# A change to a kernel

A Trainium2 kernel in raw Bass. Each change is traced through the code before it is run; then its result is given, and at the end why.

## The inputs

The reference program's inputs, by name, type and shape:

~~~text
x: float32 [128, 64, 128]
ctx_1024: float32 [128, 64, 128]
mask_1x1xSxS2_if1: int32 [1, 1, 64, 64]
mask_BxS2_if1: int32 [128, 64]
g_xattn: float32 [4]
g_ffn: float32 [4]
L0_xattn_Wq: float32 [128, 128]
L0_xattn_Wk: float32 [128, 128]
L0_xattn_Wv: float32 [128, 128]
L0_xattn_Wp: float32 [128, 128]
L0_xattn_bp: float32 [128]
L0_ffn_ln_gamma: float32 [128]
L0_ffn_ln_beta: float32 [128]
L0_ffn_router_w: float32 [8, 128]
L0_ffn_gate_up_w: float32 [8, 768, 128]
L0_ffn_down_w: float32 [8, 128, 384]
L0_ffn_shared_gate_up_w: float32 [256, 128]
L0_ffn_shared_down_w: float32 [128, 128]
L1_xattn_Wq: float32 [128, 128]
L1_xattn_bq: float32 [128]
L1_xattn_Wk: float32 [128, 128]
L1_xattn_bk: float32 [128]
L1_xattn_Wv: float32 [128, 128]
L1_xattn_bv: float32 [128]
L1_xattn_Wo: float32 [128, 128]
L1_xattn_bo: float32 [128]
L1_ffn_gate_w: float32 [8, 128]
L1_ffn_gate_b: float32 [8]
L1_ffn_rms_w: float32 [8]
L1_ffn_w1: float32 [8, 128, 256]
L1_ffn_b1: float32 [8, 256]
L1_ffn_w2: float32 [8, 256, 128]
L1_ffn_b2: float32 [8, 128]
L2_xattn_w_q: float32 [128, 128]
L2_xattn_w_k: float32 [128, 128]
L2_xattn_w_v: float32 [128, 128]
L2_xattn_w_o: float32 [128, 128]
L2_ffn_weight: float32 [128, 128]
L2_ffn_bias: float32 [128]
L3_xattn_Wq: float32 [16, 128, 8]
L3_xattn_bq: float32 [16, 8]
L3_xattn_Wk: float32 [16, 128, 8]
L3_xattn_bk: float32 [16, 8]
L3_xattn_Wv: float32 [16, 128, 8]
L3_xattn_bv: float32 [16, 8]
L3_xattn_Wo: float32 [128, 128]
L3_xattn_bo: float32 [128]
L3_ffn_router_w: float32 [8, 128]
L3_ffn_w1: float32 [8, 512, 128]
L3_ffn_b1: float32 [8, 512]
L3_ffn_w2: float32 [8, 128, 512]
L3_ffn_b2: float32 [8, 128]
~~~

## The kernel

This version passes the check below. Parts that the changes do not touch are left out, as marked.

~~~python
from contextlib import ExitStack
import numpy as np
import concourse.bass as bass
from concourse import mybir
F32 = mybir.dt.float32
F16 = mybir.dt.float16
BF16 = mybir.dt.bfloat16
F8 = mybir.dt.float8e4
I32 = mybir.dt.int32
ALU = mybir.AluOpType
ACT = mybir.ActivationFunctionType
AX = mybir.AxisListType.X
P = 128
BATCH, SEQ, D = 128, 64, 128
H, DH = 16, 8
TOK = BATCH * SEQ
TILES = TOK // P
LT = 4
CW = LT * P
CHUNKS = TILES // LT
NP = CHUNKS + 1
# ... lines 22 to 24 left out
PAIRS = H // 2
E = 8
EPS = 1e-5
NEG = 1e30
ATTN_SCALE = 1.0 / float(np.sqrt(np.float32(DH)))
GROUPS = {1: [2 * E]}
K0 = 4
# ... lines 32 to 36 left out
ATT = [0, 1, 3, 5]
FFP = {1: 2, 2: 4}
# ... lines 39 to 41 left out
SLOT = 256
NB = 2 * TOK // SLOT + E
XROWS = E * REGION + SLOT
YROWS = NB * SLOT
# ... lines 46 to 48 left out
WBUF = 3
def program(nc, a, out):
    xg = nc.dram_tensor("xg", (XROWS, D), F32, kind="Internal").ap()
    yg = nc.dram_tensor("yg", (YROWS, D), F32, kind="Internal").ap()
    with ExitStack() as ctx:
        def sb(name, shape, dt=F32):
            return ctx.enter_context(nc.sbuf_tensor(name, shape, dt))
# ... lines 56 to 58 left out
        def sem(name):
            sems[name] = ctx.enter_context(nc.semaphore(name))
            return sems[name]
# ... lines 62 to 77 left out
        ctxT = sb("ctxT", [P, 2, CW])
# ... lines 79 to 87 left out
        zeros = sb("zeros", [P, 2, D])
        gbo = sb("gbo", [P, D])
        aT = sb("aT", [P, CW])
        rden = sb("rden", [P, CW])
# ... lines 92 to 103 left out
        ve = sb("ve", [P, LT])
        rstd = sb("rstd", [P, LT])
# ... lines 106 to 113 stand in the diff
        rw = sb("rw", [P, 3, E])
        rbc = sb("rbc", [P, 4, E])
# ... lines 116 to 118 left out
        xin = sb("xin", [P, WBUF, 2, D])
        ysb = sb("ysb", [P, WBUF, 2, D])
# ... lines 121 to 145 left out
        psS = psum("psS", 1024)
        psT = psum("psT", 1024)
        psO = psum("psO", 512)
        psY = psum("psY", 512)
        psX = psum("psX", 512)
        psQ = psum("psQ", 512)
# ... lines 152 to 158 stand in the diff
        xt_ps, xt_sb = map(sem, ("xt_ps", "xt_sb"))
# ... lines 160 to 165 stand in the diff
        for n in (1,):
            FF[n] = {k: sem(f"{k}{n}") for k in ("up_ps", "act_ok", "dn_ps", "g_done", "r_ps", "r_seq", "r_act", "r_exp")}
        MO = {}
# ... lines 169 to 179 stand in the diff
        zero_done, pad_done = map(sem, ("zero_done", "pad_done"))
        q8_ok, q16_ok, f_ps, f16_ok, fb_ok, x_f = map(sem, ("q8_ok", "q16_ok", "f_ps", "f16_ok", "fb_ok", "x_f"))
        CREDITED = [pt_ok, s_sub, t_ps, pv_ps, at_sb, y_ps, x_up, s_ps,
                    f_ps, f16_ok, fb_ok, q16_ok, x_f]
        for n in FF:
            CREDITED += [FF[n][k] for k in ("dn_ps", "g_done", "act_ok", "up_ps")]
        def val(i, u, per, plus):
            return per * u + plus if i is None else i * (2 * per) + (per * u + plus)
        def barrier(e, n):
            e.drain().then_inc(phase_done, 1)
            e.wait_ge(phase_done, 5 * (n + 1))
        def xs(i, u, t, n=1):
# ... lines 192 to 197 stand in the diff
            else:
                e.wait_ge(q_ev, val(i, u, QUSES[lay], qbase(lay) + 2))
        def qbase(lay):
            return NP * sum(QUSES[:lay]) + (lay + 1 if lay else 0)
# ... lines 202 to 207 left out
        def _(sp):
            nconst = [0]
            def load(dst, src, s=const_in, **kw):
                sp.dma_start(dst, src, **kw).then_inc(s, 16)
                nconst[0] += s is const_in
# ... lines 213 to 219 left out
            load(b2[:, :], a["b2"])
            load(rw[:, :, :], a["rw"])
            load(rbc[:, :, :], a["rbc"].broadcast_to([P, 4, E]))
            load(bias2[:, :], a["L2_bias"].broadcast_to([P, D]))
            load(wqs[:, 0, :], a["L2_w"])
            load(tri[:, :], a["tri"])
# ... lines 226 to 232 stand in the diff
                load(w_att[:, 0:6 if lay == 0 else 4, :], a[f"watt{lay}"], watt_in)
                def load_ffn():
                    load(w_ffn[:, 0:a[f"wffn{lay}"].shape[1]], a[f"wffn{lay}"], wffn_in, max_dma_last_dim=8192)
# ... lines 236 to 245 stand in the diff
                        sp.wait_ge(kt_ok, val(i, u, 1, 1))
                    else:
                        sp.wait_ge(q_ev, val(i, u, QUSES[lay], qbase(lay) + 1))
                    for h in range(H):
                        sp.dma_start(kexp[DH * h:DH * h + DH, b, h % PAIRS, :], kT[DH * h:DH * h + DH, :]).then_inc(kexp_in, 16)
                def masks(i, u):
                    at = slice(u * LT, u * LT + LT) if i is None else bass.ds(sp.snap(i * (2 * LT) + u * LT), LT)
# ... lines 253 to 261 stand in the diff
                spread_k(None, 0)
# ... lines 263 to 281 stand in the diff
                for x in range(E):
                    row = sp.value_load(padrow[0:1, x:x + 1], min_val=0, max_val=E * REGION - SLOT)
                    sp.dma_start(xg[bass.ds(row, SLOT), :].rearrange("(t p) d -> p t d", p=P),
                                 zeros[:, :, :]).then_inc(pad_done, 16)
                sp.wait_ge(pad_done, 16 * E * (1 + lay // 3))
                sp.wait_ge(m["sc_done"], 16 * 2 * TILES)
                def rows_in(j):
                    b = j % WBUF
                    if j >= WBUF:
                        sp.wait_ge(m["t_ps"], j - WBUF + 1)
                    row = sp.value_load(table[0:1, j, 0:1], min_val=0, max_val=E * REGION)
                    sp.dma_start(xin[:, b, :, :], xg[bass.ds(row, SLOT), :].rearrange("(t p) d -> p t d", p=P))                        .then_inc(m[f"xl{b}"], 16)
                def weights_in(j):
                    b = j % WBUF
                    if j >= WBUF:
                        sp.wait_ge(m["dn_ps"], j - WBUF + 1)
                        if lay == 3:
# ... lines 299 to 317 stand in the diff
                    sp.wait_ge(MO[3]["c_ok"], u + 1)
                    sp.dma_start(out_t[:, u * LT:(u + 1) * LT, :],
                                 x_sb[:, u * CW:(u + 1) * CW].rearrange("p (t d) -> p t d", d=D)).then_inc(out_done, 16)
                sp.wait_ge(out_done, 16 * CHUNKS)
# ... lines 322 to 339 left out
        def _(pool):
            e = pool
            for s in CREDITED:
                e.sem_inc(s, K0)
# ... lines 344 to 367 left out
            def ln(ph, i, u):
                n = val(i, u, 1, ph * NP + 1)
                e.wait_ge(ln_mv, n)
                e.tensor_tensor(ve[:, :], mv[:, :, 1], eps[:, :], ALU.add).then_inc(ln_eps, 1)
                e.wait_ge(ln_eps, n)
                e.tensor_tensor(rstd[:, :], ve[:, :], mhalf[:, :], ALU.pow).then_inc(ln_rstd, 1)
# ... lines 374 to 380 left out
            def rope_k(i, u):
                rope(i, u, 0, v3(kT[:, :], 8), cosk[:, :].rearrange("p (a b) -> p a b", a=1).broadcast_to([P, 8, SEQ]),
                     sink[:, :].rearrange("p (a b) -> p a b", a=1).broadcast_to([P, 8, SEQ]), kt_ok, 0)
            def rope_v(i, u):
                rot = v3(kv_rot[:, :], 8)
                e.wait_ge(q_ev, val(i, u, 5, 4))
                e.tensor_tensor(v3(v32[:, :], 8), v3(v32[:, :], 8),
                                cosv[:, :].rearrange("p (a b) -> p a b", a=1).broadcast_to([P, 8, SEQ]), ALU.mult).then_inc(rope1, 1)
                e.tensor_tensor(rot, rot, sinv[:, :].rearrange("p (a b) -> p a b", a=1).broadcast_to([P, 8, SEQ]), ALU.mult)\
                    .then_inc(rope1, 1)
                e.wait_ge(rope1, val(i, u, 4, 4))
                if i is not None or u >= 2:
                    e.wait_ge(pv_ps, val(i, u - 1, LT, K0))
                for par in range(2):
                    rows_ = slice(64 * par, 64 * par + 64)
# ... lines 396 to 401 stand in the diff
                e.wait_ge(ln_xn, val(i, u, 1, ATT[lay] * NP + 1))
                e.tensor_tensor(v3(xs(i, u, 0, LT), LT), v3(xs(i, u, 0, LT), LT),
                                gbo[:, :].rearrange("p (a d) -> p a d", a=1).broadcast_to([P, LT, D]), ALU.add).then_inc(x_b, 1)
            def gather(lay, u):
                m = MO[lay]
                if u >= 2:
                    e.wait_ge(m["c_ok"], u - 1)
                for c in range(2):
                    for t in range(LT):
                        e.indirect_dma_start(
                            out=gio[:, u % 2, c * LT + t, :], out_offset=None, in_=yg,
                            in_offset=bass.IndirectOffsetOnAxis(
                                ap=posi[:, u // 2, c, (u % 2) * LT + t:(u % 2) * LT + t + 1], axis=0),
                            bounds_check=YROWS - 1).then_inc(m[f"gi{u % 2}"], 16)
            def attention(lay):
                if lay == 0:
                    rope_k(None, 0)
                if lay == 1:
                    gather(0, 0)
                    gather(0, 1)
                ln(ATT[lay], None, 0)
# ... lines 423 to 444 stand in the diff
                    e.wait_ge(zero_done, 16)
                def norm(g):
# ... lines 447 to 455 left out
                    e.tensor_tensor(mrstd[:, g % 2, :], mrstd[:, g % 2, :],
                                    mhalf[:, 0:1].broadcast_to([P, GT]), ALU.pow).then_inc(m["rstd"], 1)
# ... lines 458 to 476 left out
            def feed_forward(lay):
                ln(FFP[lay], None, 0)
                if lay == 1:
                    route1(None, 0)
                with e.Fori(0, CHUNKS // 2) as i:
                    for u in range(2):
# ... lines 483 to 492 stand in the diff
            feed_forward(1)
            barrier(e, 4)
# ... lines 495 to 497 left out
            barrier(e, 6)
            attention(3)
# ... lines 500 to 505 stand in the diff
        @block.scalar
        def _(act):
            e = act
            e.wait_ge(init, N_INIT)
            e.wait_ge(const_in, 16 * N_CONST)
            e.dma_start(xg[E * REGION:, :].rearrange("(t p) d -> p t d", p=P),
                        zeros[:, :, :]).then_inc(zero_done, 16)
            e.activation(tg[:, :], tg[:, :], ACT.Tanh).then_inc(setup, 1)
            def xt(ph, i, u):
                n = val(i, u, 1, ph * NP + 1)
                e.wait_ge(xt_ps, n)
                if i is not None or u >= 2:
                    if ph in ATT:
                        lay = ATT.index(ph)
                        e.wait_ge(q_ps, val(i, u - 1, QUSES[lay], qbase(lay)))
                    else:
                        e.wait_ge(FF[1]["up_ps"], val(i, u - 1, sum(GROUPS[1]), K0))
                e.activation(xT[:, u % 2, :], psX[:, :], ACT.Copy).then_inc(xt_sb, 1)
# ... lines 524 to 528 left out
            def k_out(lay, i, u):
                n0 = lay * NK
                if i is not None or u + n0 > 0:
                    e.wait_ge(kexp_in, val(i, u, 16 * H, 16 * H * n0))
                if i is not None or u >= 2:
                    e.wait_ge(s_ps, val(i, u - 1, LT, K0 + lay * NS))
                kw = {} if lay in (0, 2) else {"bias": vec[:, (1 if lay == 1 else 4):(2 if lay == 1 else 5)]}
                q_use(lay, i, u, 0, kT[:, :], **kw)
                if lay == 0:
                    if i is not None or u > 0:
                        e.wait_ge(v_ok, val(i, u, 1, 0))
                    q_use(lay, i, u, 1, kv_rot[:, :])
            def v_out(lay, i, u):
                if lay == 0:
                    if i is not None or u > 0:
                        e.wait_ge(v_ok, val(i, u, 1, 0))
# ... lines 545 to 549 left out
                if i is not None or u >= 2:
                    e.wait_ge(pv_ps, val(i, u - 1, LT, K0 + lay * TILES))
                for par in range(2):
                    rows_ = slice(64 * par, 64 * par + 64)
# ... lines 554 to 556 left out
            def q_out(lay, i, u):
                if i is not None or u >= 2:
                    e.wait_ge(s_ps, val(i, u - 1, LT, K0 + lay * NS))
                kw = {} if lay in (0, 2) else {"bias": vec[:, (8 if lay == 1 else 9):(9 if lay == 1 else 10)]}
                q_use(lay, i, u, QUSES[lay] - 1, qT[:, u % 2, :], scale=ATTN_SCALE, **kw)
            def exps(lay, i, u, s):
                e.wait_ge(s_sub, val(i, u, LT, K0 + lay * NS + s + 1))
                e.activation(sc[:, s % 2], sc[:, s % 2], ACT.Exp).then_inc(p_ok, 1)
            def p_high(lay, i, u, s):
# ... lines 566 to 571 stand in the diff
                if lay != 0:
                    e.activation(kv_rot[:, 0:P], ident[:, :], ACT.Identity, bias=vec[:, (2 if lay == 1 else 5):(3 if lay == 1 else 6)],
                                 scale=0.0).then_inc(bv_ok, 1)
                e.wait_ge(gb_ps, lay - lay // 3 + 1)
                e.activation(gbo[:, :], psX[:, 0:D], ACT.Copy, scale=tg[:, lay:lay + 1]).then_inc(gb_ok, 1)
            def attention(lay):
                bias_out(lay)
                k_out(lay, None, 0)
                v_out(lay, None, 0)
# ... lines 581 to 604 stand in the diff
                e.wait_ge(f["r_seq"], val(i, u, RSTEPS[1], REXP[1][0]))
                e.activation(rt[:, 4, :], rt[:, 3, :], ACT.Exp, scale=2.0 * float(np.sqrt(E))).then_inc(f["r_exp"], 1)
            def feed_forward(lay):
                if lay == 2:
                    return
                ph = FFP[lay]
                f, nb = FF[lay], sum(GROUPS[lay])
                def block_act(i, u, hb):
                    n = u * nb + hb
                    e.wait_ge(f["up_ps"], val(i, u, nb, K0 + hb + 1))
                    e.wait_ge(f["dn_ps"], val(i, u, nb, K0 + hb - 3))
                    e.activation(hbuf[:, n % 4, :], psU[n % 4], ACT.Gelu, bias=b1[:, hb:hb + 1]).then_inc(f["act_ok"], 1)
# ... lines 617 to 626 left out
            def dispatch(lay):
                m = MO[lay]
                def turned(g, c):
                    n = 2 * g + c
                    e.wait_ge(m["xt_ps"], n + 1)
                    if lay == 0:
# ... lines 633 to 635 left out
                        e.activation(xT[:, c, :], psX[:, :], ACT.Identity, bias=vec[:, 7:8], scale=vec[:, 6:7])\
                            .then_inc(m["xt_sb"], 1)
                    else:
                        if n >= 2:
                            e.wait_ge(m["r_ps"], g)
                        e.activation(xT[:, c, :], psX[:, :], ACT.Copy).then_inc(m["xt_sb"], 1)
# ... lines 642 to 661 left out
            def experts(lay):
# ... lines 663 to 673 left out
                for j in range(NB):
# ... lines 675 to 682 left out
                    else:
                        e.wait_ge(m["wl%d" % (j % WBUF)], 16 * (j // WBUF + 1))
                        if j >= 2:
                            e.wait_ge(m["dn_ps"], j - 1)
                        for k in range(n):
                            if k % 2 == 0:
                                e.wait_ge(m["up_ps"], 2 * j + k // 2 + 1)
                            act = e.activation(mh[:, b, k * SLOT:(k + 1) * SLOT], psB[b][0][:, k * SLOT:(k + 1) * SLOT],
                                               ACT.Gelu_apprx_tanh, bias=wg[:, j % WBUF, 1024 + k:1025 + k])
                        act.then_inc(m["act_ok"], 1)
# ... lines 693 to 716 left out
        def _(pe):
            e = pe
            e.wait_ge(init, N_INIT)
            e.wait_ge(const_in, 16 * N_CONST)
# ... lines 721 to 728 stand in the diff
                    m = e.transpose(psX[:, t * P:(t + 1) * P], xn[:, t, :], ident[:, :])
                m.then_inc(xt_ps, 1)
            def q_free(lay, i, u, j):
                n0 = qbase(lay) + j
# ... lines 733 to 739 stand in the diff
            def v_proj(lay, i, u):
                for j, w in enumerate((2, 5) if lay == 0 else (2,)):
                    q_free(lay, i, u, j + (2 if lay == 0 else 1))
                    for t in range(2 * LT):
                        for par in range(2):
                            m = e.matmul(psQ[64 * par:64 * par + 64, t * SEQ:(t + 1) * SEQ], ctxT[:, u % 2, t * SEQ:(t + 1) * SEQ],
                                         w_att[:, w, 64 * par:64 * par + 64], start=True, stop=True)
                    m.then_inc(q_ps, 1)
            def q_proj(lay, i, u):
                e.wait_ge(xt_sb, val(i, u, 1, ATT[lay] * NP + 1))
                q_free(lay, i, u, QUSES[lay] - 1)
                e.matmul(psQ[:, :], w_att[:, 0, :], xT[:, u % 2, :], start=True, stop=True).then_inc(q_ps, 1)
            def scores(lay, i, u, s):
                b = u % 2
                if s == 0:
                    e.wait_ge(kexp_in, val(i, u, 16 * H, 16 * H * (lay * NK + 1)))
                    e.wait_ge(q_ev, val(i, u, QUSES[lay], qbase(lay) + QUSES[lay]))
                e.wait_ge(s_sub, val(i, u, LT, K0 + lay * NS + s))
                masked = lay in (1, 2)
# ... lines 759 to 770 stand in the diff
                        m = e.matmul(psS[64 * half:64 * half + 64, 512 * k:512 * k + 512], qT[64 * k:64 * k + 64, b, c:c + SEQ],
                                     kexp[64 * k:64 * k + 64, b, :, c:c + SEQ], start=not masked, stop=True)
                m.then_inc(s_ps, 1)
            def p_turn(lay, i, u, s):
                e.wait_ge(p_ok, val(i, u, LT, lay * NS + s + 1))
                e.wait_ge(pt_ok, val(i, u, LT, lay * NT + s + K0))
                for r in range(PAIRS):
                    m = e.transpose(psT[:, r * P:(r + 1) * P], sc[:, s % 2, 2 * r:2 * r + 2, :].rearrange("p a b -> p (a b)"), ident[:, :])
                m.then_inc(t_ps, 1)
            def weigh(lay, i, u, s):
                b = u % 2
                if s == 0:
                    v_ready(e, lay, i, u)
                    e.wait_ge(at_sb, val(i, u, 1, lay * CHUNKS + K0))
                e.wait_ge(pt_ok, val(i, u, LT, lay * NT + s + 1 + K0))
# ... lines 786 to 797 left out
                m.then_inc(pv_ps, 1)
            def bias_row(lay):
# ... lines 800 to 803 left out
                    e.matmul(psX[:, 0:D], kv_rot[:, 0:P], w_att[:, 3, :], start=True, stop=False)
                e.matmul(psX[:, 0:D], ones[0:1, :], rows[0:1, lay, :], start=(lay == 0), stop=True).then_inc(gb_ps, 1)
# ... lines 806 to 812 stand in the diff
            def attention(lay):
                e.wait_ge(watt_in, 16 * (lay + 1))
                bias_row(lay)
                k_proj(lay, None, 0)
                v_proj(lay, None, 0)
# ... lines 818 to 823 stand in the diff
                def turn(i, u):
# ... lines 825 to 845 stand in the diff
                f = FF[1]
                e.wait_ge(xt_sb, val(i, u, 1, FFP[1] * NP + 1))
                if i is not None or u > 0:
# ... lines 849 to 853 left out
            def dispatch(lay):
                m = MO[lay]
                def turn_x(g, c):
# ... lines 857 to 859 left out
                    if n >= 1:
                        e.wait_ge(m["xt_sb"], n)
# ... lines 862 to 864 left out
                def route(g, c):
                    e.wait_ge(m["xt_sb"], 2 * g + c + 1)
# ... lines 867 to 965 left out
            def feed_forward(lay):
                ph = FFP[lay]
# ... lines 968 to 1041 left out
        def _(dve):
            e = dve
            e.wait_ge(init, N_INIT)
            e.wait_ge(const_in, 16 * N_CONST)
# ... lines 1046 to 1052 stand in the diff
            e.tensor_scalar(wq8[:, 0, :], w, 0.5, None, ALU.mult, saturate=False)
            e.tensor_scalar(half, w, 16.0, -16.0, ALU.min, ALU.max)
            e.tensor_tensor(big, w, w, ALU.mult).then_inc(wq_ok, 1)
            e.wait_ge(wq_ok, 2)
            e.tensor_scalar(wq8[:, 1, :], half, 1.0, None, ALU.mult, saturate=False)
# ... lines 1058 to 1060 left out
            e.tensor_copy(half, wq8[:, 1, :]).then_inc(wq_ok, 1)
            e.wait_ge(wq_ok, 5)
            e.tensor_tensor(full, full, half, ALU.subtract).then_inc(wq_ok, 1)
# ... lines 1064 to 1066 left out
            e.tensor_tensor(wq16[:, :], full, half, ALU.add).then_inc(wq_ok, 1)
            def ln(ph, i, u):
                ln_stats(i, u)
                ln_apply(ph, i, u)
            def ln_stats(i, u):
                for t in range(LT):
                    m = e.bn_stats(st[:, t, :], xs(i, u, t))
                e.drain()
                for t in range(LT):
                    m = e.bn_aggr(mv[:, t, :], st[:, t, :])
                m.then_inc(ln_mv, 1)
            def ln_apply(ph, i, u):
                n = val(i, u, 1, ph * NP + 1)
                e.wait_ge(ln_rstd, n)
                e.wait_ge(ln_mv, n)
                if i is not None or ph * NP + u > 0:
                    e.wait_ge(xt_ps, val(i, u, 1, ph * NP))
                for t in range(LT):
                    m = e.tensor_scalar(xn[:, t, :], xs(i, u, t), mv[:, t, 0:1], rstd[:, t:t + 1], ALU.subtract, ALU.mult)
                m.then_inc(ln_xn, 1)
            def over_keys(col):
                return col.rearrange("p (a b) -> p a b", b=1).broadcast_to([P, H, SEQ])
            def shift(lay, i, u, s):
                n = val(i, u, LT, lay * NS + s + 1)
                e.wait_ge(s_ps, val(i, u, LT, K0 + lay * NS + s + 1))
                e.wait_ge(t_ps, val(i, u, LT, K0 + lay * NT + s - 1))
                src = v3(psS[:, :], H)
                e.tensor_reduce(mx[:, :], src, AX, ALU.max).then_inc(s_max, 1)
# ... lines 1095 to 1102 stand in the diff
            def x_update(lay, i, u):
                e.wait_ge(y_ps, val(i, u, 1, K0 + lay * CHUNKS + 1))
                if lay != 2:
                    e.wait_ge(x_b, val(i, u, 1, (lay - lay // 3) * CHUNKS + 1))
                e.scalar_tensor_tensor(xs(i, u, 0, LT), psX[:, :], tg[:, lay:lay + 1], xs(i, u, 0, LT),
# ... lines 1108 to 1114 stand in the diff
                for c in range(2):
                    if c == 1:
                        e.drain()
                    for t in range(LT):
                        t8 = (u % 2) * LT + t
                        mm = e.scalar_tensor_tensor(xs(None, u, t), gio[:, u % 2, c * LT + t, :],
                                                    gts[:, u // 2, c, t8:t8 + 1], xs(None, u, t), ALU.mult, ALU.add)
                mm.then_inc(m["c_ok"], 1)
                if lay == 0:
                    e.wait_ge(m["c_ok"], u + 1)
            def attention(lay):
                if lay == 2:
# ... lines 1127 to 1160 stand in the diff
            def over(col):
                return col.rearrange("p (a b) -> p a b", b=1).broadcast_to([P, LT, E])
            def vec8(k):
                return rbc[:, k:k + 1, :].broadcast_to([P, LT, E])
            def logits():
                return psQ[:, 0:LT * E].rearrange("p (t x) -> p t x", t=LT)
            def dispatch(lay):
# ... lines 1168 to 1191 left out
                def pick(g):
# ... lines 1193 to 1205 left out
                    for c in range(2):
                        src = per8(2 + c)
# ... lines 1208 to 1283 left out
            def block_table(lay):
# ... lines 1285 to 1318 left out
                e.wait_ge(m["cnt_ps"], 1 + k[0])
                e.drain().then_inc(m["tab"], 1)
            def result_rows(lay):
# ... lines 1322 to 1324 left out
                e.tensor_tensor(tn[:, 0, :], tn[:, 2, :], tn[:, 1, :], ALU.subtract).then_inc(m["yrow"], 1)
                e.wait_ge(m["yrow"], 1)
                e.scalar_tensor_tensor(tn[:, 3, :], tn[:, 0, :], float(SLOT), rbc[:, 3, :], ALU.mult, ALU.subtract)                    .then_inc(m["yrow"], 1)
                e.wait_ge(m["yrow"], 2)
                e.tensor_tensor(prod, msel[:, :, :, :, :].rearrange("p g c t x -> p (g c t) x"),
                                tn[:, 3:4, :].broadcast_to([P, NG * 2 * GT, E]), ALU.mult).then_inc(m["yrow"], 1)
                e.wait_ge(m["yrow"], 3)
                e.tensor_reduce(off, prod, AX, ALU.add).then_inc(m["yrow"], 1)
                e.wait_ge(m["yrow"], 4)
                e.wait_ge(m["sc_done"], 16 * 2 * TILES)
                e.tensor_tensor(posi[:, :, :, :].rearrange("p g c t -> p (g c t)"),
                                mpos[:, :, :, :].rearrange("p g c t -> p (g c t)"), off, ALU.add).then_inc(m["yrow"], 1)
            def experts(lay):
                m, n = MO[lay], HB[lay]
                def gate(j):
                    b = j % 2
                    e.wait_ge(m["act_ok"], j + 1)
                    if j >= 2:
                        e.wait_ge(m["dn_ps"], j - 1)
                    e.tensor_tensor(mh[:, b, 2 * SLOT:3 * SLOT], psB[b][0][:, 3 * SLOT:4 * SLOT], msg[:, b, 2 * SLOT:3 * SLOT],
                                    ALU.mult)
                    e.tensor_tensor(mh[:, b, 0:2 * SLOT], psB[b][1][:, :], msg[:, b, 0:2 * SLOT], ALU.mult)\
                        .then_inc(m["h_ok"], 1)
# ... lines 1348 to 1354 stand in the diff
                    else:
                        e.wait_ge(m["wl%d" % (j % WBUF)], 16 * (j // WBUF + 1))
                        e.tensor_tensor(ysb[:, j % WBUF, :, :], y, wg[:, j % WBUF, 1028:1156].rearrange(
                            "p (a d) -> p a d", a=1).broadcast_to([P, 2, D]), ALU.add).then_inc(m["y_ok"], 1)
# ... lines 1359 to 1396 left out
            def feed_forward(lay):
                ph = FFP[lay]
# ... lines 1399 to 1467 left out
def kernel(**inputs):
    import concourse.bacc as bacc
    from concourse.bass_utils import run_bass_kernel_spmd
    def arr(name):
        return np.asarray(inputs[name])
# ... lines 1473 to 1479 left out
    partner = np.arange(D) ^ 1
    heads4 = np.arange(D).reshape(2, 4, 2, DH)
    order = heads4.transpose(2, 1, 0, 3).reshape(-1)
    back = heads4.transpose(1, 0, 2, 3).reshape(-1)
    def stack(*ms):
# ... lines 1485 to 1491 stand in the diff
        "sinv": np.concatenate([sin[:, order[:64]], sin[:, order[64:]]]),
        "gates": np.concatenate([arr("g_xattn"), arr("g_ffn")])[None, :],
        "mask_qk": arr("mask_1x1xSxS2_if1")[0, 0],
        "mask_bk": np.concatenate([arr("mask_BxS2_if1").reshape(TILES, 2, SEQ),
                                   np.ones((2 * LT, 2, SEQ), arr("mask_BxS2_if1").dtype)]).transpose(1, 0, 2)[None],
# ... lines 1497 to 1544 left out
~~~

## The check

Each version is built for the chip and then run in the instruction-level simulator with its race detector on. The run must end, and the outputs must be finite and agree with the reference within bounds. A version can fail by a data race, a semaphore race, a deadlock, NaN or inf, wrong values, a read of memory that it has not written, or a refusal by the build. The simulator fills memory that was never written with NaN and refuses most reads of bytes that still belong to an earlier tile.

## Change 1, to the kernel above

~~~diff
--- before.py
+++ after.py
@@ -106,8 +106,8 @@
         mhalf = sb("mhalf", [P, LT])
         eps = sb("eps", [P, LT])
         eps1 = sb("eps1", [P, LT])
-        m_int = sb("m_int", [P, LT, SEQ], I32)
-        negm = sb("negm", [P, 2, LT, SEQ], BF16)
+        m_int = sb("m_int", [P, 2, LT, SEQ], I32)
+        negm = sb("negm", [P, 2, 2, LT, SEQ], BF16)
         ident16 = sb("ident16", [P, P], BF16)
         b1 = sb("b1", [P, 16])
         b2 = sb("b2", [E, D])
@@ -152,7 +152,8 @@
         psU = [psS[:, 0:512], psS[:, 512:1024], psT[:, 0:512], psT[:, 512:1024]]
         psG = [psO, psY]
         psB = [(psS, psO), (psT, psQ)]
-        const_in, x_in, ctx_in, kexp_in = map(sem, ("const_in", "x_in", "ctx_in", "kexp_in"))
+        const_in, x_in, kexp_in = map(sem, ("const_in", "x_in", "kexp_in"))
+        ctx_in = [sem("ctx_in0"), sem("ctx_in1")]
         watt_in, wffn_in, mask_in, out_done, x_rest = map(sem, ("watt_in", "wffn_in", "mask_in", "out_done", "x_rest"))
         init, setup, wq_ok, phase_done = map(sem, ("init", "setup", "wq_ok", "phase_done"))
         ln_mv, ln_eps, ln_rstd, ln_xn = map(sem, ("ln_mv", "ln_eps", "ln_rstd", "ln_xn"))
@@ -160,6 +161,7 @@
         q_ps, q_ev, rope1, kt_ok, v_ok = map(sem, ("q_ps", "q_ev", "rope1", "kt_ok", "v_ok"))
         s_ps, s_max, s_sub, p_ok, t_ps, pt_ok, pv_ps, rd_ok, at_sb = map(
             sem, ("s_ps", "s_max", "s_sub", "p_ok", "t_ps", "pt_ok", "pv_ps", "rd_ok", "at_sb"))
+        s_go, ln_d = map(sem, ("s_go", "ln_d"))
         bv_ok, gb_ps, gb_ok, x_b, y_ps, x_up = map(sem, ("bv_ok", "gb_ps", "gb_ok", "x_b", "y_ps", "x_up"))
         m_ok = sem("m_ok")
         FF = {}
@@ -169,11 +171,12 @@
         for n in (0, 3):
             MO[n] = {k: sem(f"m_{k}{n}") for k in (
                 "mv", "ve", "rstd", "xn", "xt_ps", "xt_sb", "r_ps", "seq", "exp", "rank_ps", "sc_done",
-                "cnt_ps", "tab", "yrow", "t_ps", "t_sb", "up_ps", "act_ok", "h_ok", "dn_ps", "y_ok", "y_st",
+                "cnt_ps", "tab", "yrow", "t_ps", "t_sb", "up_ps", "act_ok", "h_ok", "dn_ps", "y_ok",
                 "g_in", "c_ok")}
             for k in range(WBUF):
                 MO[n][f"xl{k}"] = sem(f"m_xl{k}_{n}")
                 MO[n][f"wl{k}"] = sem(f"m_wl{k}_{n}")
+                MO[n][f"ys{k}"] = sem(f"m_ys{k}_{n}")
             for k in range(2):
                 MO[n][f"gi{k}"] = sem(f"m_gi{k}_{n}")
         su_ps, su_act, su_h, sd_ps, su_x = map(sem, ("su_ps", "su_act", "su_h", "sd_ps", "su_x"))
@@ -192,6 +195,9 @@
             if i is None:
                 return x_sb[:, (u * LT + t) * D:(u * LT + t + n) * D]
             return x_sb[:, bass.ds(i * (2 * CW) + (u * LT + t) * D, n * D)]
+        def ctx_count(lay, i, u):
+            n = 16 * (lay * (10 - u % 2) + u // 2 + 1)
+            return n if i is None else i * 16 + n
         def v_ready(e, lay, i, u):
             if lay == 0:
                 e.wait_ge(v_ok, val(i, u, 1, 1))
@@ -226,7 +232,7 @@
             load(tcon[:, :], a["tcon"].broadcast_to([P, 32 + NB + E * E]))
             load(tg[:, :], a["gates"].broadcast_to([P, 8]))
             for b in range(2):
-                load(m_int[b * SEQ:(b + 1) * SEQ, 0, :], a["mask_qk"])
+                load(m_int[b * SEQ:(b + 1) * SEQ, 0, 0, :], a["mask_qk"])
             assert nconst[0] == N_CONST
             sp.wait_ge(init, N_INIT)
             def attention(lay):
@@ -236,10 +242,12 @@
                 def ctx_load(i, u):
                     if i is None:
                         src = a["ctxT"][:, u * CW:(u + 1) * CW]
+                        if u >= 2:
+                            v_ready(sp, lay, i, u - 2)
                     else:
                         src = a["ctxT"][:, bass.ds(sp.snap(i * (2 * CW) + u * CW), CW)]
                         v_ready(sp, lay, i, u - 2)
-                    sp.dma_start(ctxT[:, u % 2, :], src).then_inc(ctx_in, 16)
+                    sp.dma_start(ctxT[:, u % 2, :], src).then_inc(ctx_in[u % 2], 16)
                 def spread_k(i, u):
                     b = u % 2
                     if lay == 0:
@@ -253,9 +261,8 @@
                     sp.wait_ge(m_ok, val(i, u, 1, 1))
                     for b in range(2):
                         src = a["mask_bk"][:, b, at, :]
-                        sp.dma_start(m_int[b * SEQ:(b + 1) * SEQ, :, :], src.broadcast_to([SEQ, LT, SEQ])).then_inc(mask_in, 16)
+                        sp.dma_start(m_int[:, b, :, :], src.broadcast_to([P, LT, SEQ])).then_inc(mask_in, 16)
                 ctx_load(None, 0)
-                sp.wait_ge(ctx_in, 16 * (lay * (NP + 1) + 1))
                 ctx_load(None, 1)
                 if lay == 0:
                     load(x_tiles[:, LT:, :], x_dram[:, LT:, :], x_rest)
@@ -263,19 +270,21 @@
                 if lay == 2:
                     masks(None, 0)
                     masks(None, 1)
+                ctx_load(None, 2)
                 spread_k(None, 1)
                 if lay in (0, 1):
                     load_ffn()
                 with sp.Fori(0, CHUNKS // 2) as i:
                     for u in range(2):
-                        ctx_load(i, u + 2)
+                        ctx_load(i, u + 3)
                         if lay == 2:
                             masks(i, u + 2)
                         spread_k(i, u + 2)
                 sp.wait_ge(kexp_in, 16 * H * NK * (lay + 1))
                 if lay == 2:
                     sp.wait_ge(mask_in, 32 * NK)
-                sp.wait_ge(ctx_in, 16 * (NP + 1) * (lay + 1))
+                sp.wait_ge(ctx_in[0], 160 * (lay + 1))
+                sp.wait_ge(ctx_in[1], 144 * (lay + 1))
             def experts(lay):
                 m = MO[lay]
                 sp.wait_ge(m["tab"], 1)
@@ -299,19 +308,14 @@
                             sp.wait_ge(m["y_ok"], j - WBUF + 1)
                     row = sp.value_load(table[0:1, j, 1:2], min_val=0, max_val=(E - 1) * P)
                     sp.dma_start(wg[:, b, 0:WROW[lay]], a[f"wmoe{lay}"][bass.ds(row, P), :]).then_inc(m[f"wl{b}"], 16)
-                def block_out(j):
-                    sp.wait_ge(m["y_ok"], j + 1)
-                    sp.dma_start(yg[j * SLOT:(j + 1) * SLOT, :].rearrange("(t p) d -> p t d", p=P), ysb[:, j % WBUF, :, :])                        .then_inc(m["y_st"], 16)
                 for j in range(WBUF):
                     rows_in(j)
                     weights_in(j)
                 for j in range(NB):
                     if j + WBUF < NB:
                         rows_in(j + WBUF)
-                    block_out(j)
                     if j + WBUF < NB:
                         weights_in(j + WBUF)
-                sp.wait_ge(m["y_st"], 16 * NB)
             def store():
                 out_t = out.rearrange("(t p) d -> p t d", p=P)
                 for u in range(CHUNKS):
@@ -396,6 +400,7 @@
                     m = e.tensor_tensor(v2[rows_, u % 2, :, :].rearrange("p t (x y) -> p (t x) y", y=32)[:, :, DH * par:DH * par + DH],
                                     v3(v32[rows_, :], 64), v3(kv_rot[rows_, :], 64), ALU.add)
                 m.then_inc(v_ok, 1)
+                e.wait_ge(v_ok, val(i, u, 1, 1))
             def x_bias(lay, i, u):
                 if lay == 2:
                     return
@@ -423,22 +428,32 @@
                 if lay == 0:
                     rope_v(None, 0)
                     rope_k(None, 1)
+                ln(ATT[lay], None, 1)
+                if lay == 1:
+                    gather(0, 2)
                 if lay != 2:
                     e.wait_ge(gb_ok, lay - lay // 3 + 1)
+                def turn(i, u):
+                    if lay == 0:
+                        rope_v(i, u + 1)
+                    if i is not None or u + 2 <= CHUNKS:
+                        ln(ATT[lay], i, u + 2)
+                    x_bias(lay, i, u)
+                    if lay == 0:
+                        rope_k(i, u + 2)
+                    if lay == 1 and u + 3 < CHUNKS:
+                        gather(0, u + 3)
                 if lay == 1:
                     for u in range(CHUNKS):
-                        if u + 2 < CHUNKS:
-                            gather(0, u + 2)
-                        ln(ATT[lay], None, u + 1)
-                        x_bias(lay, None, u)
+                        turn(None, u)
                     return
-                with e.Fori(0, CHUNKS // 2) as i:
-                    for u in range(2):
-                        ln(ATT[lay], i, u + 1)
-                        x_bias(lay, i, u)
-                        if lay == 0:
-                            rope_v(i, u + 1)
-                            rope_k(i, u + 2)
+                turn(None, 0)
+                turn(None, 1)
+                with e.Fori(0, (CHUNKS - 4) // 2) as i:
+                    turn(i, 2)
+                    turn(i, 3)
+                turn(None, CHUNKS - 2)
+                turn(None, CHUNKS - 1)
             def dispatch(lay):
                 m = MO[lay]
                 if lay == 0:
@@ -483,10 +498,19 @@
                         ln(FFP[lay], i, u + 1)
                         if lay == 1:
                             route1(i, u + 1)
+            def results_out(lay):
+                m = MO[lay]
+                for j in range(NB):
+                    e.wait_ge(m["y_ok"], j + 1)
+                    e.dma_start(yg[j * SLOT:(j + 1) * SLOT, :].rearrange("(t p) d -> p t d", p=P), ysb[:, j % WBUF, :, :])\
+                        .then_inc(m[f"ys{j % WBUF}"], 16)
+                for b in range(WBUF):
+                    e.wait_ge(m[f"ys{b}"], 16 * (NB // WBUF))
             attention(0)
             barrier(e, 0)
             dispatch(0)
             barrier(e, 1)
+            results_out(0)
             barrier(e, 2)
             attention(1)
             barrier(e, 3)
@@ -500,6 +524,7 @@
             barrier(e, 7)
             dispatch(3)
             barrier(e, 8)
+            results_out(3)
             barrier(e, 9)
             for u in range(CHUNKS):
                 gather(3, u)
@@ -566,6 +591,12 @@
                 e.wait_ge(t_ps, val(i, u, LT, K0 + lay * NT + s + 1))
                 e.wait_ge(pv_ps, val(i, u, LT, K0 + lay * TILES + s - 1))
                 e.activation(pT[:, s % 2, :], psT[:, :], ACT.Copy).then_inc(pt_ok, 1)
+            def inverse(lay, i, u):
+                e.wait_ge(pv_ps, val(i, u, LT, K0 + lay * TILES + LT))
+                e.wait_ge(at_sb, val(i, u, 1, K0 + lay * CHUNKS))
+                e.activation(rden[:, :], psY[:, :], ACT.Ln).then_inc(ln_d, 1)
+                e.wait_ge(ln_d, val(i, u, 1, lay * CHUNKS + 1))
+                e.activation(rden[:, :], rden[:, :], ACT.Exp, scale=-1.0).then_inc(rd_ok, 1)
             def bias_out(lay):
                 if lay == 2:
                     return
@@ -581,24 +612,29 @@
                 xt(ATT[lay], None, 0)
                 q_out(lay, None, 0)
                 k_out(lay, None, 1)
+                xt(ATT[lay], None, 1)
                 exps(lay, None, 0, 0)
                 exps(lay, None, 0, 1)
                 p_high(lay, None, 0, 0)
                 def turn(i, u):
                     for s in range(LT):
+                        if s == 1:
+                            q_out(lay, i, u + 1)
+                        if s == 3 and (i is not None or u + 2 <= CHUNKS):
+                            xt(ATT[lay], i, u + 2)
                         p_high(lay, i, *ahead(u, s, 1))
                         exps(lay, i, *ahead(u, s, 2))
                         if s == 0:
                             v_out(lay, i, u + 1)
-                            xt(ATT[lay], i, u + 1)
-                        if s == 1:
-                            q_out(lay, i, u + 1)
-                        if s == 3:
+                        if s == 2:
                             k_out(lay, i, u + 2)
+                    inverse(lay, i, u)
                 turn(None, 0)
-                with e.Fori(0, (CHUNKS - 2) // 2) as i:
-                    turn(i, 1)
+                turn(None, 1)
+                with e.Fori(0, (CHUNKS - 4) // 2) as i:
                     turn(i, 2)
+                    turn(i, 3)
+                turn(None, CHUNKS - 2)
                 turn(None, CHUNKS - 1)
             def route_exp(i, u):
                 f = FF[1]
@@ -721,8 +757,10 @@
             def ln_t(ph, i, u):
                 n = val(i, u, 1, ph * NP + 1)
                 e.wait_ge(ln_xn, n)
-                if ph in ATT and (i is not None or u > 1):
-                    e.wait_ge(x_up, val(i, u - 2, 1, K0 + ATT.index(ph) * CHUNKS + 1))
+                if ph in ATT and (i is not None or u >= 4):
+                    e.wait_ge(x_up, val(i, u - 4, 1, K0 + ATT.index(ph) * CHUNKS + 1))
+                if ph in ATT and i is None and u in (1, 2, 3):
+                    e.wait_ge(xt_sb, ph * NP + u)
                 if ph not in ATT and (i is not None or u > 0):
                     e.wait_ge(xt_sb, val(i, u, 1, ph * NP))
                 for t in range(LT):
@@ -733,7 +771,7 @@
                 if i is not None or QUSES[lay] * u + n0 > 0:
                     e.wait_ge(q_ev, val(i, u, QUSES[lay], n0))
             def k_proj(lay, i, u):
-                e.wait_ge(ctx_in, val(i, u, 16, 16 * (lay * (NP + 1) + 1)))
+                e.wait_ge(ctx_in[u % 2], ctx_count(lay, i, u))
                 for j, w in enumerate((1, 4) if lay == 0 else (1,)):
                     q_free(lay, i, u, j)
                     e.matmul(psQ[:, :], w_att[:, w, :], ctxT[:, u % 2, :], start=True, stop=True).then_inc(q_ps, 1)
@@ -759,12 +797,14 @@
                 if masked:
                     if s == 0:
                         e.wait_ge(m_ok, 1 if lay == 1 else val(i, u, 1, 2))
-                    m = negm[:, 0, 0:1, :] if lay == 1 else negm[:, b, s:s + 1, :]
-                    for k in range(2):
-                        for half in range(2):
-                            e.matmul(psS[64 * half:64 * half + 64, 512 * k:512 * k + 512],
-                                     ident16[:, 64 * half:64 * half + 64], m.broadcast_to([P, H // 2, SEQ]),
-                                     start=True, stop=False)
+                e.sem_inc(s_go, 1)
+                if masked:
+                    for half in range(2):
+                        for k in range(2):
+                            rows_ = slice(64 * k, 64 * k + 64)
+                            m = negm[rows_, 0, 0, 0:1, :] if lay == 1 else negm[rows_, b, half, s:s + 1, :]
+                            e.matmul(psS[64 * half:64 * half + 64, 512 * k:512 * k + 512], ident16[rows_, rows_],
+                                     m.broadcast_to([64, PAIRS, SEQ]), start=True, stop=False)
                 for half in range(2):
                     for k in range(2):
                         c = s * P + half * SEQ
@@ -806,7 +846,10 @@
                 e.wait_ge(gb_ok, lay - lay // 3 + 1)
             def out_proj(lay, i, u):
                 e.wait_ge(at_sb, val(i, u, 1, lay * CHUNKS + 1 + K0))
-                e.wait_ge(xt_sb, val(i, u + 1, 1, ATT[lay] * NP + 1))
+                if i is not None or u + 3 <= CHUNKS:
+                    e.wait_ge(xt_sb, val(i, u + 3, 1, ATT[lay] * NP + 1))
+                elif u >= 1:
+                    e.wait_ge(x_up, val(i, u, 1, lay * CHUNKS + K0))
                 for t in range(LT):
                     m = e.matmul(psX[:, t * D:(t + 1) * D], aT[:, t * P:(t + 1) * P], w_att[:, 3, :], start=True, stop=True)
                 m.then_inc(y_ps, 1)
@@ -818,6 +861,7 @@
                 ln_t(ATT[lay], None, 0)
                 q_proj(lay, None, 0)
                 k_proj(lay, None, 1)
+                ln_t(ATT[lay], None, 1)
                 scores(lay, None, 0, 0)
                 scores(lay, None, 0, 1)
                 p_turn(lay, None, 0, 0)
@@ -825,21 +869,23 @@
                     for s in range(LT):
                         scores(lay, i, *ahead(u, s, 2))
                         if s == 1:
-                            ln_t(ATT[lay], i, u + 1)
+                            q_proj(lay, i, u + 1)
+                        if s == 3 and (i is not None or u + 2 <= CHUNKS):
+                            ln_t(ATT[lay], i, u + 2)
                         p_turn(lay, i, *ahead(u, s, 1))
                         weigh(lay, i, u, s)
                         if s == 0:
-                            if u > 0:
-                                out_proj(lay, i, u - 1)
                             v_proj(lay, i, u + 1)
-                        if s == 1:
-                            q_proj(lay, i, u + 1)
-                        if s == 3:
+                        if s == 2:
                             k_proj(lay, i, u + 2)
+                        if s == 3 and (i is not None or u > 0):
+                            out_proj(lay, i, u - 1)
                 turn(None, 0)
-                with e.Fori(0, (CHUNKS - 2) // 2) as i:
-                    turn(i, 1)
+                turn(None, 1)
+                with e.Fori(0, (CHUNKS - 4) // 2) as i:
                     turn(i, 2)
+                    turn(i, 3)
+                turn(None, CHUNKS - 2)
                 turn(None, CHUNKS - 1)
                 out_proj(lay, None, CHUNKS - 1)
             def router(i, u):
@@ -1046,7 +1092,7 @@
             e.wait_ge(x_in, 16)
             e.tensor_copy(ident16[:, :], ident[:, :])
             e.tensor_copy(tri16[:, :], tri[:, :])
-            e.tensor_scalar(negm[:, 0, 0, :], m_int[:, 0, :], 0.0, -NEG, ALU.is_equal, ALU.mult).then_inc(m_ok, 1)
+            e.tensor_scalar(negm[:, 0, 0, 0, :], m_int[:, 0, 0, :], 0.0, -NEG, ALU.is_equal, ALU.mult).then_inc(m_ok, 1)
             w, big, half, full = (wqs[:, k, :] for k in range(4))
             e.tensor_scalar(w, w, 448.0, -448.0, ALU.min, ALU.max).then_inc(wq_ok, 1)
             e.wait_ge(wq_ok, 1)
@@ -1095,8 +1141,6 @@
                 e.wait_ge(s_max, n)
                 e.tensor_tensor(sc[:, s % 2], src, over_keys(mx[:, :]), ALU.subtract).then_inc(s_sub, 1)
             def normalise(lay, i, u):
-                e.wait_ge(pv_ps, val(i, u, LT, K0 + lay * TILES + LT))
-                e.reciprocal(rden[:, :], psY[:, :]).then_inc(rd_ok, 1)
                 e.wait_ge(rd_ok, val(i, u, 1, lay * CHUNKS + 1))
                 e.wait_ge(y_ps, val(i, u, 1, K0 + lay * CHUNKS))
                 e.tensor_tensor(aT[:, :], psO[:, :], rden[:, :], ALU.mult).then_inc(at_sb, 1)
@@ -1108,7 +1152,7 @@
                                        ALU.mult, ALU.add).then_inc(x_up, 1)
             def masks(i, u):
                 e.wait_ge(mask_in, val(i, u, 32, 32))
-                e.tensor_scalar(negm[:, u % 2], m_int[:, :, :], 0.0, -NEG, ALU.is_equal, ALU.mult).then_inc(m_ok, 1)
+                e.tensor_scalar(negm[:, u % 2], m_int[:, :, :, :], 0.0, -NEG, ALU.is_equal, ALU.mult).then_inc(m_ok, 1)
             def combine(lay, u):
                 m = MO[lay]
                 e.wait_ge(m[f"gi{u % 2}"], 16 * 2 * LT * (u // 2 + 1))
@@ -1127,34 +1171,41 @@
                     masks(None, 0)
                 if lay == 1:
                     combine(0, 0)
+                    combine(0, 1)
                 ln(ATT[lay], None, 0)
+                if lay == 0:
+                    e.wait_ge(x_rest, 16)
+                ln(ATT[lay], None, 1)
                 for s in range(2):
                     shift(lay, None, 0, s)
-                if lay == 0:
-                    e.wait_ge(x_rest, 16)
                 def turn(i, u):
-                    if lay == 2:
-                        masks(i, u + 1)
-                    if lay == 1 and u + 1 < CHUNKS:
-                        combine(0, u + 1)
-                    ln_stats(i, u + 1)
+                    more = i is not None or u + 2 <= CHUNKS
                     for s in range(LT):
                         shift(lay, i, *ahead(u, s, 2))
                         if s == 0:
-                            ln_apply(ATT[lay], i, u + 1)
-                            if u > 0:
-                                x_update(lay, i, u - 1)
-                        if s == 3:
-                            normalise(lay, i, u)
+                            if i is not None or u >= 2:
+                                x_update(lay, i, u - 2)
+                            if lay == 2:
+                                masks(i, u + 1)
+                        if s == 1 and more:
+                            if lay == 1 and u + 2 < CHUNKS:
+                                combine(0, u + 2)
+                            ln_stats(i, u + 2)
+                        if s == 2 and more:
+                            ln_apply(ATT[lay], i, u + 2)
+                    normalise(lay, i, u)
                 if lay == 1:
                     for u in range(CHUNKS):
                         turn(None, u)
                 else:
                     turn(None, 0)
-                    with e.Fori(0, (CHUNKS - 2) // 2) as i:
-                        turn(i, 1)
+                    turn(None, 1)
+                    with e.Fori(0, (CHUNKS - 4) // 2) as i:
                         turn(i, 2)
+                        turn(i, 3)
+                    turn(None, CHUNKS - 2)
                     turn(None, CHUNKS - 1)
+                x_update(lay, None, CHUNKS - 2)
                 x_update(lay, None, CHUNKS - 1)
             def r4(k):
                 return rt[:, k, :].rearrange("p (t x) -> p t x", t=LT)
@@ -1348,7 +1399,7 @@
                 def result(j):
                     e.wait_ge(m["dn_ps"], j + 1)
                     if j >= WBUF:
-                        e.wait_ge(m["y_st"], 16 * (j - WBUF + 1))
+                        e.wait_ge(m[f"ys{j % WBUF}"], 16 * (j // WBUF))
                     y = psY[:, 0:2 * D].rearrange("p (t d) -> p t d", t=2)
                     if lay == 0:
                         e.tensor_copy(ysb[:, j % WBUF, :, :], y).then_inc(m["y_ok"], 1)
@@ -1485,7 +1536,7 @@
         return np.stack(ms, axis=1)
     arrays = {
         "x": arr("x").reshape(TOK, D),
-        "ctxT": np.concatenate([arr("ctx_1024").reshape(TOK, D).T, np.zeros((D, 2 * CW), f32)], axis=1),
+        "ctxT": np.concatenate([arr("ctx_1024").reshape(TOK, D).T, np.zeros((D, 3 * CW), f32)], axis=1),
         "ident": np.eye(P, dtype=f32),
         "cosk": cos.T, "sink": sin.T,
         "cosv": np.concatenate([cos[:, order[:64]], cos[:, order[64:]]]),
~~~

### Trace

1. Hunks in order.
- Buffers: `m_int` becomes [P,2,4,64] and `negm` [P,2,2,4,64].
- Semaphores: `ctx_in` is split by parity; `s_go`, `ln_d` and `ys0..2` are new; `y_st` goes; `ctx_count` is new.
- SP: three context loads come before the loop, then `u + 3`; mask loads go to all partitions; `block_out` is removed.
- Pool: a `v_ok` wait, a new `turn`, and `results_out` between barriers 1-2 and 8-9.
- ACT: `inverse` (Ln, then Exp) on `psY`/`rden`; `xt` runs one chunk earlier.
- PE: `ln_t` waits, 64-row mask matmuls, new `out_proj` waits, `turn` reordered.
- DVE: `normalise` loses its reciprocal, `x_update` lags by two, `combine` and `ln` lead by two, `result` waits on `ys`.
- Host: `ctxT` is padded by 3*CW.

2. Context counts. CHUNKS=16. Loads per layer are 0, 1, 2 and then 3..18: 19 loads, 10 even and 9 odd, so 160 and 144 match the closing waits. `ctx_count(0,i,4)` = 16i+48, the third-plus-i even load, which is chunk 4+2i. In layer 1, chunk 1 gives 16*(9+1)=160, the tenth odd load. Columns reach 19*512, equal to 16+3 chunks.

3. Can a load overwrite a context in use? `ctx_load(i,u+3)` waits `v_ready` for chunk u+1, the same parity. In layer 0 that is `v_ok` >= chunk+1, after both v products; `k_proj(u+1)` precedes them on PE. The previous same-parity load was waited on by `k_proj`, so two in-flight DMAs never share a count. The removed SP wait guarded only a shared semaphore, now split.

4. LN prologue. DVE runs ln(0), then in layer 0 `wait_ge(x_rest, 16)`, then ln(1). `ln_apply(1)` waits `xt_ps` 1 before overwriting `xn`. Pool's ln(1) overwrites `rstd` after `ln_mv` 2, which follows `e.drain()` after apply(0). Pool order in layer 0 is rope_k0, ln0, rope_v0, rope_k1, ln1. rope_k1 needs `k_out(1)`, which needs `v_ok` 1 and `kexp_in` 256; SP issues `spread_k(0)` before its `v_ok` wait. No cycle here.

5. psX, one bank. `ln_t(1)` waits `xt_sb` 1 (relative), `ln_t(2)` 2, `ln_t(3)` 3. `out_proj(0)` in turn 1 waits xt_sb 4, so chunk 3 has been copied. `ln_t(4)` waits x_up K0+1: x_update(0), which DVE issues in turn 2 at s=0. Middle: turn u transposes u+2 after x_update(u-2), then out_proj(u-1) waits the copy of u+2. Last: turn 14 transposes 16 and out_proj(13) waits xt_sb 17. Turn 15's out_proj(14) takes `elif` with x_up K0+14, i.e. x_update(13). out_proj(15) waits K0+15, x_update(14), issued after normalise(15). That sequence is ordered and progresses.

6. aT, rden, psO, psY. `inverse(u)` waits pv_ps for weigh(u,3) and at_sb K0+16*lay+u, so normalise(u-1) has read `rden`. Ln to Exp in place is a same-engine dependence, and `e.wait_ge(ln_d, ...+1)` covers it. normalise(u) waits rd_ok and y_ps K0+u, so out_proj(u-1) has read `aT`. weigh(u+1,0) waits at_sb for u, so psO/psY are not rewritten early. The Trainium skill, "PSUM — Partial Sum Buffer", lets ScalarE read PSUM; two engines may not be in one bank at once. ACT reads psY and DVE psO, different banks. exp(-ln d) is the reciprocal for positive d, and softmax after max subtraction gives d near 1 to 64. Its rounding is small.

7. Cross-engine cycle through turn u? s=0: PE scores(u,2) needs shift(u,1), from DVE's previous s=3, before normalise. weigh(u,0) needs normalise(u-1), which needs ACT inverse(u-1), after weigh(u-1,3). weigh(u-1,3) needs pt_ok from ACT's s=2 only.
s=1: q_proj(u+1) needs xt_sb for u+1, copied in the previous turn, and v_out(u+1) from ACT's s=0.
s=2: scores(u+1,0) uses q_out(u+1), placed by ACT at s=1; DVE then does ln_apply(u+2) after Pool ln(u+2), fed by ln_stats at s=1.
s=3: PE scores(u+1,1), ln_t(u+2), p_turn(u+1,0); ACT xt(u+2), then p_high. Orders agree.

8. Layer 0 rope. Pool turn: rope_v(u+1), ln(u+2), x_bias(u), rope_k(u+2). The `rope1` sequence stays k0,v0,k1,v1,k2, matching `val(i, u, 4, 4)`. ACT k_out(u+2) needs v_ok u+2, from the first action of that Pool turn. SP's last load, 18, waits v_ok 17, given by rope_v(16) in turn 15.

9. Layer 1 gathers. gather(2) waits c_ok 1; turn u issues u+3 after c_ok u+2, i.e. combine(u+1), the same slot. DVE combine(u+2) in turn u needs the gather from Pool turn u-1. For u=12 gather(15) is last; combine(15) falls in turn 13. x_bias(u) waits ln_xn, after combine(u) and ln_apply(u).

10. Masks. Layer 1: `m_int[b*64..,0,0,:]` holds mask_qk in both partition halves, and `negm[rows_,0,0,0:1,:]` selects them. Layer 2: each half's mask is broadcast over P and indexed `b, half, s`. `ident16[rows_, rows_]` is a 64-wide identity block. Could row tiles collide in PSUM? The PSUM page says different row tiles must not write one bank at once. Row tile k writes columns 512*k, its own bank, and score matmuls use the same k. start=True falls on each half's own quadrants before its accumulation, so no group's bits are cleared.

11. Mask timing. SP masks(u+2) waits m_ok u+3: setup plus masks 0..u+1, so m_int is free. DVE masks(u+1) follows shift(u,2), whose s_ps implies scores of chunk u-1 finished with that parity. scores(u+1,0) waits m_ok for it. Last: SP masks(17) waits 18, reached by setup plus 0..16.

12. Expert stores. NB=72, 24 per slot. `result(j)` waits `16*(j//3)`: for j=3, 16; for j=71, 368, which is block 68. Pool ends with 384 on each before the barrier, replacing SP's removed wait. One slot never has two stores in flight, and the "DMA: Bandwidth & Descriptors" page's full-count rule is met. Uses of `y_st` in omitted lines cannot be seen.

13. `s_go` is incremented and no printed line waits on it; harmless. `m_int` and `negm` grow 1 KiB each per partition and `ctxT` is unchanged on chip. The total cannot be formed.

14. Drain of layers: x_update runs 0..13 in turns and 14, 15 after, 16 in all; LN runs 17; xt 17. All match the bases NP and CHUNKS.

15. Weighing: no printed line gives a fault. The riskiest access is PE's reuse of psX by out_proj and ln_t across the deeper pipeline, closed by `e.wait_ge(xt_sb, val(i, u + 3, ...))` and `e.wait_ge(x_up, val(i, u - 4, ...))`. Residual risk lies in omitted lines and in SBUF space. The forecast is a pass.

Verdict before the run: it passes the check (chance of passing: 82 in 100).

### Result

The version passed the check.

## Why change 1 passed

A near version failed with a semaphore race:

~~~text
SemaphoreRace: SP (I-95) increments semaphore 102:ctx_in from 32 to 48 and is not ordered after PE (I-10727)'s wait for it >= 32, which can be met by SP (I-75) (incremented it to 32) and also by this update: on hardware the wait may pass after either.
~~~

From that version to this one:

~~~diff
--- before.py
+++ after.py
@@ -153,5 +153,6 @@
         psG = [psO, psY]
         psB = [(psS, psO), (psT, psQ)]
-        const_in, x_in, ctx_in, kexp_in = map(sem, ("const_in", "x_in", "ctx_in", "kexp_in"))
+        const_in, x_in, kexp_in = map(sem, ("const_in", "x_in", "kexp_in"))
+        ctx_in = [sem("ctx_in0"), sem("ctx_in1")]
         watt_in, wffn_in, mask_in, out_done, x_rest = map(sem, ("watt_in", "wffn_in", "mask_in", "out_done", "x_rest"))
         init, setup, wq_ok, phase_done = map(sem, ("init", "setup", "wq_ok", "phase_done"))
@@ -195,4 +196,7 @@
                 return x_sb[:, (u * LT + t) * D:(u * LT + t + n) * D]
             return x_sb[:, bass.ds(i * (2 * CW) + (u * LT + t) * D, n * D)]
+        def ctx_count(lay, i, u):
+            n = 16 * (lay * (10 - u % 2) + u // 2 + 1)
+            return n if i is None else i * 16 + n
         def v_ready(e, lay, i, u):
             if lay == 0:
@@ -244,5 +248,5 @@
                         src = a["ctxT"][:, bass.ds(sp.snap(i * (2 * CW) + u * CW), CW)]
                         v_ready(sp, lay, i, u - 2)
-                    sp.dma_start(ctxT[:, u % 2, :], src).then_inc(ctx_in, 16)
+                    sp.dma_start(ctxT[:, u % 2, :], src).then_inc(ctx_in[u % 2], 16)
                 def spread_k(i, u):
                     b = u % 2
@@ -260,5 +264,4 @@
                         sp.dma_start(m_int[:, b, :, :], src.broadcast_to([P, LT, SEQ])).then_inc(mask_in, 16)
                 ctx_load(None, 0)
-                sp.wait_ge(ctx_in, 16 * (lay * (NP + 2) + 1))
                 ctx_load(None, 1)
                 if lay == 0:
@@ -281,5 +284,6 @@
                 if lay == 2:
                     sp.wait_ge(mask_in, 32 * NK)
-                sp.wait_ge(ctx_in, 16 * (NP + 2) * (lay + 1))
+                sp.wait_ge(ctx_in[0], 160 * (lay + 1))
+                sp.wait_ge(ctx_in[1], 144 * (lay + 1))
             def experts(lay):
                 m = MO[lay]
@@ -397,4 +401,5 @@
                                     v3(v32[rows_, :], 64), v3(kv_rot[rows_, :], 64), ALU.add)
                 m.then_inc(v_ok, 1)
+                e.wait_ge(v_ok, val(i, u, 1, 1))
             def x_bias(lay, i, u):
                 if lay == 2:
@@ -767,5 +772,5 @@
                     e.wait_ge(q_ev, val(i, u, QUSES[lay], n0))
             def k_proj(lay, i, u):
-                e.wait_ge(ctx_in, val(i, u, 16, 16 * (lay * (NP + 2) + 1)))
+                e.wait_ge(ctx_in[u % 2], ctx_count(lay, i, u))
                 for j, w in enumerate((1, 4) if lay == 0 else (1,)):
                     q_free(lay, i, u, j)
~~~

The place most easily broken is the context prefetch. SP now issues `ctx_load(None, 2)` before the loop, behind `spread_k(None, 0)` and `v_ready` for chunk 0. In layer 0 those wait for `kt_ok` >= 1 and `v_ok` >= 1, which say nothing about PE having passed `k_proj(lay, None, 1)` or about chunk 1's load having completed.

In the near version all loads shared `ctx_in`, and PE waited for 32 before using chunk 1. The message says SP (I-95), raising it from 32 to 48, is not ordered after that wait, which SP (I-75) was meant to meet. By the counts, the step to 32 (I-75) is layer 0's load of chunk 1, and the step from 32 to 48 (I-95) is its load of chunk 2. The deciding rule is the message's. The DMA page supports it: when two DMAs in flight share a semaphore, the later one's partial increments can fill the earlier one's count.

Here `.then_inc(ctx_in[u % 2], 16)` puts chunk 2 on `ctx_in[0]`, while chunk 1's wait is on `ctx_in[1]`. The next increment of `ctx_in[1]`, chunk 3, follows `v_ready` for chunk 1, hence PE's chunk 1 `k_proj` wait. `ctx_count` fits: 10 even and 9 odd loads per layer, ending at 160 and 144 times `lay + 1`. The near diff's added Pool wait on `v_ok` is not tied to this message.

The trace in hindsight. The forecast was right. Steps 2 and 3 decided it: the 19 loads split into 10 and 9, and step 3's "never share a count" is the point the near version's message confirms. Step 15 ranked the `psX` reuse as riskiest instead, so the proven risk was closed but not singled out.

Steps 6 and 7 lean on left-out lines (`weigh`, `ahead`, `v_out`), step 12 on unseen uses of `y_st`, and step 13 could not form the space total. The pass settles the build and space doubts, and the ordering doubts for the simulator only. Rounding of the Ln and Exp inverse on the chip is not run.

To carry over. When a change prefetches one DMA further ahead, check for each consumer's wait that the next increment of the same semaphore is ordered after it or after the increments it counts; if neither, give each buffer slot its own semaphore and recount per layer.
